# A change to a kernel

A Trainium2 kernel in raw Bass. Each change is traced through the code before it is run; then its result is given, and at the end why.

## The inputs

From the reference program:

~~~python
kernel_name = 'mk_decoder_postln_d1_seqx_r2_bb03a1'
~~~

The reference program's inputs, by name, type and shape:

~~~text
x: float32 [4, 1024, 512]
ctx_1024: float32 [4, 1024, 512]
mask_Bx1xSxS2_ik1: int32 [4, 1, 1024, 1024]
L0_attn_Wq: float32 [512, 512]
L0_attn_bq: float32 [512]
L0_attn_Wk: float32 [512, 512]
L0_attn_bk: float32 [512]
L0_attn_Wv: float32 [512, 512]
L0_attn_bv: float32 [512]
L0_attn_Wf: float32 [512, 512]
L0_attn_bf: float32 [512]
L0_ffn_w_gate: float32 [1536, 512]
L0_ffn_w_up: float32 [1536, 512]
L0_ffn_w_down: float32 [512, 1536]
~~~

## The kernel

This version passes the check below. Parts that the changes do not touch are left out, as marked.

~~~python
from contextlib import ExitStack
import numpy as np
import concourse.bass as bass
from concourse import mybir
F32 = mybir.dt.float32
F16 = mybir.dt.float16
BF16 = mybir.dt.bfloat16
I32 = mybir.dt.int32
ALU = mybir.AluOpType
ACT = mybir.ActivationFunctionType
AX = mybir.AxisListType
RMAX = bass.bass_isa.ReduceOp.max
ds = bass.ds
P = 128
B, S, D = 4, 1024, 512
H, HD = 16, 32
# ... lines 17 to 20 left out
ST = S // P
GT = 512
NG = T // GT
TG = GT // P
# ... lines 25 to 27 left out
BIG = 32768.0
SM = float(1.0 / np.sqrt(HD))
# ... lines 30 to 41 left out
    def sb(self, name, shape, dt):
        return self.ctx.enter_context(self.nc.sbuf_tensor(name, shape, dt))
    def ps(self, name, shape, dt=F32):
        return self.ctx.enter_context(self.nc.psum_tensor(name, shape, dt))
    def sem(self, name):
        self.sems.append(self.nc.alloc_semaphore(name=name))
        return self.sems[-1]
def make_identities(nc, kit):
    c = {}
    c["idf"] = kit.sb("idf", [P, P], F32)
    c["idh"] = kit.sb("idh", [P, P], F16)
    c["idbig"] = kit.sb("idbig", [P, P], F16)
    made = kit.sem("id_made")
    with nc.Block() as block:
        @block.gpsimd
        def _(pool):
# ... lines 58 to 60 left out
            for t, v in (("idf", 1.0), ("idh", 1.0), ("idbig", BIG)):
                nc.gpsimd.affine_select(out=c[t][:], in_=c[t][:], compare_op=ALU.not_equal, fill=v, base=0,
                                        pattern=[[-1, P]], channel_multiplier=1).then_inc(made, 1)
# ... lines 64 to 67 left out
class Turner:
# ... lines 69 to 74 left out
    def turn(self, nc, pe, n, d, src):
        pe.wait_ge(self.lo_done, n + 1)
        for tt in range(TG):
            mm = nc.tensor.transpose(self.bank[d % 2][:, tt * P:(tt + 1) * P], src[:, tt, d * P:(d + 1) * P], self.c["idf"][:])
# ... lines 79 to 85 left out
def split_matmuls(nc, out, terms):
    for n, (a, b) in enumerate(terms):
        mm = nc.tensor.matmul(out, a, b, start=(n == 0), stop=(n == len(terms) - 1))
# ... lines 89 to 92 left out
def preparation_phase(nc, c, x, Wq, bq, Wk, bk, Wv, bv, qk_dram, v_dram, context, k2_dram, v2_dram,
# ... lines 94 to 96 left out
    NW = 3
    with ExitStack() as ctx:
        kit = Kit(nc, ctx)
        sb, sem = kit.sb, kit.sem
# ... lines 101 to 148 left out
        with nc.Block() as block:
# ... lines 150 to 228 left out
            def _(pe):
# ... lines 230 to 232 left out
                with pe.Fori(0, NG // 2) as i:
                    for v in range(2):
                        g = i * 2 + v
                        pe.wait_ge(tr.lo_done, x_bank(g - 1, KT) + 2)
                        for e in ORDER:
# ... lines 238 to 257 left out
                            if kind == "m":
                                pe.wait_ge(m_made, (g * TG + n) * 2 + 2)
                                pe.wait_ge(m_copied, g * TG + n)
                                for k in range(ST):
                                    mm = nc.tensor.transpose(mask_t[:, k, :], nq[n % 2][:, k * P:(k + 1) * P], c["idh"][:])
                                mm.then_inc(m_turned, 1)
                            if kind == "w" and weight_tile(v, n) is not None:
# ... lines 265 to 267 left out
                                for d in range(KT):
                                    mm = nc.tensor.transpose(w_t[:, d, :], wq[k % NW][:, d * P:(d + 1) * P], c["idf"][:])
# ... lines 270 to 315 left out
            def _(dve):
                dve.sem_inc(y_done, 4)
                dve.sem_inc(l_done, 4)
                tr.prime(dve)
                def split_projection(j):
                    src = w32[j]
                    dve.wait_ge(w_in[j], 16 * KT)
                    nc.vector.tensor_scalar(src[:], src[:], WSCALE, None, ALU.mult).then_inc(one, 1)
# ... lines 324 to 328 left out
                    for k in range(KT):
                        dve.wait_ge(one, 2 * TG + j * 5 + 2 + k)
                        mm = nc.vector.tensor_tensor(order(wl[j], k), given(k), order(wh[j], k), ALU.subtract)
                    mm.then_inc(wsplit, 1)
                def quantise(i, k):
# ... lines 334 to 336 left out
                    nc.vector.tensor_reduce(wscale[:], blocks(w[k % NW]), AX.X, ALU.max, apply_absolute_value=True).then_inc(g_steps, 1)
                    dve.wait_ge(g_steps, n * 5 + 1)
                    nc.vector.tensor_scalar(wscale[:], wscale[:], 1.0 / 7.0, 1e-12, ALU.mult, ALU.max).then_inc(g_steps, 1)
# ... lines 340 to 342 left out
                    nc.vector.tensor_tensor(blocks(wr), blocks(w[k % NW]), spread(winv), ALU.mult).then_inc(g_steps, 1)
                    dve.wait_ge(g_steps, n * 5 + 4)
                    nc.vector.tensor_scalar(wr[:], wr[:], MAGIC, -MAGIC, ALU.add, ALU.add).then_inc(g_steps, 1)
                    dve.wait_ge(g_steps, n * 5 + 5)
                    nc.vector.tensor_tensor(blocks(wq[k % NW]), blocks(wr), spread(wscale), ALU.mult).then_inc(g_quant, 1)
                def mask_inputs(g, v, n):
# ... lines 349 to 352 left out
                    nc.vector.tensor_scalar(mb[j][:], m32[j][:], 0.0, -BIG * BIG, ALU.is_equal, ALU.mult).then_inc(m_made, 1)
                    nc.vector.tensor_scalar(nq[j][:], m32[j][:], 0.0, -BIG, ALU.is_equal, ALU.mult).then_inc(m_made, 1)
                for t in (v65, u65):
                    for tt in range(TG):
                        nc.vector.memset(t[:, :, tt, HD:HD + 1], 1.0).then_inc(one, 1)
# ... lines 358 to 362 left out
                with dve.Fori(0, NG // 2) as i:
                    for v in range(2):
                        g = i * 2 + v
                        for e in ORDER:
                            kind, n = e[0], int(e[1:])
                            if kind == "o":
# ... lines 369 to 378 left out
                                else:
# ... lines 380 to 384 left out
                                    nc.vector.scalar_tensor_tensor(out=y32[:, tt], in0=acc[n % 4][:], scalar=1.0 / WSCALE, in1=bvb[:],
                                                                   op0=ALU.mult, op1=ALU.add).then_inc(y_done, 1)
                                    dve.wait_ge(y_done, g * NO + n + 5)
                                    dve.wait_ge(v_out, g * 16)
                                    nc.vector.tensor_copy(v65[:, :, tt, 0:HD], by_head(y32[:, tt])).then_inc(h_done, 1)
# ... lines 390 to 393 left out
                            if kind == "w" and weight_tile(v, n) is not None:
                                k = weight_tile(v, n)
                                dve.wait_ge(g_hi, i * WT + k + 1)
                                nc.vector.scalar_tensor_tensor(out=gl[k % NW][:], in0=w_t[:], scalar=FSCALE, in1=gh[k % NW][:],
                                                               op0=ALU.mult, op1=ALU.subtract).then_inc(g_lo, 1)
            @block.gpsimd
            def _(pool):
                pool.wait_ge(b_in, 16 * 10)
                nc.gpsimd.partition_broadcast(bvb[:], bvr[:]).then_inc(b_all, 1)
                with pool.Fori(0, NG // 2) as i:
                    for v in range(2):
                        g = i * 2 + v
                        for e in ORDER:
                            kind, n = e[0], int(e[1:])
                            if kind == "o":
# ... lines 409 to 412 left out
                                else:
                                    tt = n - 8
                                    nc.gpsimd.tensor_tensor(v65[:, :, tt, HD + 1:VW], by_head(y32[:, tt]),
                                                            v65[:, :, tt, 0:HD], ALU.subtract).then_inc(l_done, 1)
                            if kind == "u":
                                pool.wait_ge(uh_done, g * TG + n + 1)
                                nc.gpsimd.tensor_tensor(u65[:, :, n, HD + 1:VW], by_head(cs[v][:, n]),
                                                        u65[:, :, n, 0:HD], ALU.subtract).then_inc(ul_done, 1)
SLEAD = 19
ELEAD = 6
NQK = 4
NPR = 8
UH = ST
INPUT = tuple(range(ST))
BIG_FIRST = (7, 0, 6, 1, 5, 2, 4, 3), (0, 7, 1, 6, 2, 5, 3, 4)
# ... lines 428 to 440 stand in the diff
        sb = lambda n, s, d: kit.sb(f"{name}_{n}", s, d)
        qa = [sb(f"qa{j}", [P, S], F16) for j in range(NQK)]
        ka = [sb(f"ka{j}", [P, S], F16) for j in range(NQK)]
        vh = [sb(f"vh{j}", [P, ST, VW], F16) for j in range(NQK)]
        p32 = [sb(f"p32_{j}", [P, S], F32) for j in range(NPR)]
# ... lines 446 to 452 stand in the diff
        rden = [sb(f"rden{j}", [P, ST], F32) for j in range(2)]
        ost = sb("ost", [P, ST, HB * HD], F32)
        sc = [kit.ps(f"{name}_sc{j}", [P, S]) for j in range(2)]
        stp = [kit.ps(f"{name}_st{j}", [P, GT]) for j in range(2)]
        ob = [kit.ps(f"{name}_o{j}", [P, ST // 2, VW]) for j in range(2)]
        qk_in = [sem(f"qk_in{j}") for j in range(NQK)]
# ... lines 459 to 465 stand in the diff
        pv_done = sem("pv_done")
        o_read = sem("o_read")
        o_recip, o_half, o_scaled = sem("o_recip"), sem("o_half"), sem("o_scaled")
        o_out = sem("o_out")
        ready = sem("ready")
        stood = sem("stood")
        if causal:
            kc = sb("kc", [P, ST], F32)
# ... lines 474 to 480 stand in the diff
        else:
            mb = [sb(f"mb{j}", [P, S], BF16) for j in range(ST)]
            nm = [sb(f"nm{j}", [P, S], F16) for j in range(ST)]
            mb_in, nm_in = [sem(f"mb_in{j}") for j in range(ST)], [sem(f"nm_in{j}") for j in range(ST)]
        def key_range(n, qt):
            if not causal:
                return 0, S
            return (0, (qt + 1) * P) if n % 2 == 0 else (qt * P, S)
        def query_range(n, kt):
            if not causal:
                return 0, S
            return (kt * P, S) if n % 2 == 0 else (0, (kt + 1) * P)
        def rows_of(u):
            n, k = divmod(u, UH)
            return n, k, (BIG_FIRST[n % 2] if causal else INPUT)[k]
        def keys_of(u):
            n, k = divmod(u, UH)
            return n, k, (BIG_FIRST[1 - n % 2] if causal else INPUT)[k]
        def chunks(n, kt):
# ... lines 500 to 507 stand in the diff
                step(0, t, False)
            with eng.Fori(1, NI - 1) as i:
                for t in range(HB * UH):
                    step(i, t, False)
            for t in range(HB * UH):
                step(NI - 1, t, True)
# ... lines 514 to 521 stand in the diff
            @block.sync
            def _(sp):
                def load_head(i, n):
                    j, row = n % NQK, (i * HB + n) % (B * H) * HD
                    for dst, src, part in ((qa, q_dram[0], 0), (qa, q_dram[0], 1), (qa, q_dram[1], 2),
                                           (ka, k_dram[0], 0), (ka, k_dram[1], 1), (ka, k_dram[0], 2)):
                        sp.dma_start(dst[j][part * HD:(part + 1) * HD, :],
                                     src.rearrange("b r t -> (b r) t")[ds(row, HD), :]).then_inc(qk_in[j], 16)
# ... lines 530 to 538 stand in the diff
                def store(i):
                    sp.wait_ge(o_scaled, i * HB + HB + 1)
                    sp.dma_start(out_dram[ds(i // (H // HB) * S, S), ds(i % (H // HB) * (HB * HD), HB * HD)].rearrange("(t p) n -> p t n", p=P),
                                 ost[:]).then_inc(o_out, 16)
                def load_mb(b, qt):
                    sp.dma_start(mb[qt][:], mb_dram[ds(b * S + qt * P, P), :]).then_inc(mb_in[qt], 16)
                def load_nm(b, kt):
                    sp.dma_start(nm[kt][:], nm_dram.rearrange("b k q -> (b k) q")[ds(b * S + kt * P, P), :]).then_inc(nm_in[kt], 16)
                def step(i, t, last, next_batch=None, first=False):
# ... lines 548 to 576 stand in the diff
                    load_head(0, n)
                    if n < NQK - 1:
                        load_values(0, n)
                    if n == 0 and not causal:
                        for q in range(UH):
                            load_mb(0, q)
                if not causal:
# ... lines 584 to 594 stand in the diff
                for t in range(HB * UH):
                    step(0, t, False, first=True)
                with sp.Fori(1, NB - 1) as i:
                    for t in range(HB * UH):
                        step(i, t, False)
                for t in range(HB * UH):
                    step(NB - 1, t, False, None if causal else 1)
                with sp.Fori(1, B - 1) as b:
# ... lines 603 to 605 left out
                    for t in range(HB * UH):
                        step(b * NB + (NB - 1), t, False, None if causal else b + 1)
                with sp.Fori(NI - NB, NI - 1) as i:
                    for t in range(HB * UH):
                        step(i, t, False)
                for t in range(HB * UH):
                    step(NI - 1, t, True)
                store(NI - 1)
                sp.wait_ge(o_out, 16 * NI)
                for j in range(NQK):
                    sp.wait_ge(qk_in[j], 96 * (NI + 1))
# ... lines 617 to 661 stand in the diff
                        if not causal:
                            mm = nc.tensor.matmul(out[:, 0:w], c["idbig"][:], nm[kt][:, q0:q1], start=False, stop=True)
                        mm.then_inc(chunked, 1)
                        cc += 1
                def values(i, u):
                    n, at, kt = keys_of(u)
# ... lines 668 to 674 stand in the diff
                    for qt in range(a // P, z // P):
                        q = slice(qt * P, (qt + 1) * P)
                        out = ob[qt // 4]
                        first = at == 0 and qt % 4 == 0
                        last_kt = at == max(keys_of(n * UH + k)[1] for k in range(UH)
                                            if query_range(n, keys_of(n * UH + k)[2])[0] <= qt * P < query_range(n, keys_of(n * UH + k)[2])[1])
                        nc.tensor.matmul(out[:, qt % 4, :], high[:, q], vh[n % NQK][:, kt, :], start=first, stop=False, skip_group_check=True)
                        mm = nc.tensor.matmul(out[:, qt % 4, 0:HD + 1], plo[u % NPR][:, q], vh[n % NQK][:, kt, 0:HD + 1],
                                              start=False, stop=last_kt, skip_group_check=True)
# ... lines 684 to 698 stand in the diff
                steps(pe, prologue, step)
            @block.scalar
            def _(act):
                act.sem_inc(expd, 2)
                def exps(i, u):
                    n, at, kt = keys_of(u)
                    act.wait_ge(pv_done, i * (HB * UH) + u - NPR + 1 + PRIME)
                    if causal and at == 0:
                        act.wait_ge(strip_in[n % NQK], (i + n // NQK + 1) * 16)
                    cc = chunks_before(u)
                    for q0, q1 in chunks(n, kt):
                        act.wait_ge(chunked, i * CS + cc + 1)
                        bias = strip[n % NQK][:, S + kt:S + kt + 1] if causal else 0.0
# ... lines 712 to 721 stand in the diff
                        n = t // UH
                        head = i * HB + n
                        act.wait_ge(pv_done, i * (HB * UH) + t + 1 + PRIME)
                        act.wait_ge(o_scaled, head)
                        for j in range(2):
                            nc.scalar.copy(oraw[n % 2][:, 4 * j:4 * j + 4, :], ob[j][:, :, 0:HD + 1]).then_inc(o_half, 1)
                steps(act, prologue, step)
            @block.vector
# ... lines 730 to 755 stand in the diff
                        bias = strip[n % NQK][:, S - w:S] if n % 2 == 0 else strip[n % NQK][:, 0:w]
                    else:
                        if n % HB == 0:
                            dve.wait_ge(mb_in[qt], (i + n // HB) // (H // HB) * 16 + 16)
                        bias = mb[qt][:]
# ... lines 761 to 784 stand in the diff
                    for j in range(2):
                        qs = slice(4 * j, 4 * j + 4)
                        dve.wait_ge(o_half, head * 2 + j + 1)
                        nc.vector.tensor_tensor(osum[n % 2][:, qs, :], ob[j][:, :, HD + 1:VW], oraw[n % 2][:, qs, 0:HD],
                                                ALU.add).then_inc(o_read, 1)
                def scale(i, n):
                    head, m = i * HB + n, n % HB
                    nc.vector.reciprocal(rden[n % 2][:], oraw[n % 2][:, :, HD]).then_inc(o_recip, 1)
# ... lines 793 to 796 left out
                    nc.vector.tensor_tensor(ost[:, :, m * HD:(m + 1) * HD], osum[n % 2][:],
                                            rden[n % 2][:].unsqueeze(2).to_broadcast([P, ST, HD]), ALU.mult).then_inc(o_scaled, 1)
# ... lines 799 to 801 left out
                def step(i, t, last):
# ... lines 803 to 805 left out
                    ahead(i, t + SLEAD, last)
# ... lines 807 to 810 left out
                gather(NI - 1, HB - 1)
                scale(NI - 1, HB - 1)
            @block.gpsimd
# ... lines 814 to 819 stand in the diff
                    for j in range(2):
# ... lines 821 to 836 stand in the diff
                def prologue():
                    if causal:
                        for n in range(H):
                            nc.gpsimd.tensor_scalar(strips[:, n, 0:S], ramp[n % 2][:], slopes[:, n:n + 1], 1.0, ALU.mult, ALU.mult).then_inc(strip_made, 1)
                    for u in range(ELEAD - 1):
                        low(0, u)
                def step(i, t, last):
                    if within(last, t + ELEAD - 1):
                        low(i, t + ELEAD - 1)
                steps(pool, prologue, step)
class Norm:
# ... lines 848 to 856 left out
    def statistics(self, nc, dve, n, j, r):
        nc.vector.bn_stats(self.st[j][:], r).then_inc(self.steps, 1)
        dve.wait_ge(self.steps, n * 3 + 1)
        dve.sem_inc(self.stood, 1)
        nc.vector.bn_aggr(self.mv[j][:], self.st[j][:]).then_inc(self.steps, 1)
        dve.wait_ge(self.steps, n * 3 + 2)
        nc.vector.tensor_scalar(self.mv[j][:, 1:2], self.mv[j][:, 1:2], EPS, None, ALU.add).then_inc(self.steps, 1)
# ... lines 864 to 866 left out
    def scale(self, nc, dve, n, j, out, r):
# ... lines 868 to 870 left out
        return nc.vector.tensor_scalar(out, r, self.mv[j][:, 0:1], self.rs[j][:, 0:1], ALU.subtract, ALU.mult)
def projection_phase(nc, c, attn, x, Wf, bf, x1_dram, q_dram):
    with ExitStack() as ctx:
# ... lines 874 to 877 left out
        at = [kit.sb(f"at{v}", [P, TG, D], F32) for v in range(2)]
# ... lines 879 to 892 left out
        with nc.Block() as block:
            @block.sync
            def _(sp):
                sp.dma_start(at[0][:], token_group(attn, 0)).then_inc(a_in[0], 16)
                for s in range(4):
                    sp.dma_start(w32[s * HD:(s + 1) * HD, :, :],
                                 Wf.rearrange("(r k m e) n -> r m e k n", r=2, m=2, e=HD)[s % 2, s // 2]).then_inc(w_in, 16)
                sp.dma_start(bfr[:], bf.rearrange("(o n) -> o n", o=1)).then_inc(b_in, 16)
                sp.dma_start(xs[0][:], token_group(x, 0)).then_inc(x_in[0], 16)
                sp.dma_start(at[1][:], token_group(attn, 1)).then_inc(a_in[1], 16)
                sp.dma_start(xs[1][:], token_group(x, 1)).then_inc(x_in[1], 16)
                def step(i, last):
                    for v in range(2):
                        g = i * 2 + v
                        sp.wait_ge(tr.turned, g * KT + KT)
                        if not last or v == 0:
                            sp.dma_start(at[v][:], token_group(attn, (g + 2) % NG)).then_inc(a_in[v], 16)
# ... lines 910 to 924 left out
            def _(pool):
# ... lines 926 to 928 left out
                with pool.Fori(0, NG // 2) as i:
                    for v in range(2):
                        pool.wait_ge(x_in[v], i * 16 + 16)
                        for tt in range(TG):
                            nc.gpsimd.tensor_tensor(xs[v][:, tt, :], xs[v][:, tt, :], bfb[:], ALU.add).then_inc(biased, 1)
            @block.tensor
            def _(pe):
# ... lines 936 to 939 left out
                def turn_x1(g, v, tt):
# ... lines 941 to 943 left out
                    for d in range(KT):
                        mm = nc.tensor.transpose(xt[:, d, :], x1[v][:, tt, d * P:(d + 1) * P], c["idf"][:])
                    mm.then_inc(x_turned, 1)
# ... lines 947 to 1016 left out
def second_norm_phase(nc, attn, x1_dram, x2, x2_dram, xmax, loads):
# ... lines 1018 to 1021 left out
    with ExitStack() as ctx:
# ... lines 1023 to 1030 left out
        added, stats, aggregated, root, recip, scaled, maxed, done, stood = (kit.sem(f"s_{n}") for n in (
# ... lines 1032 to 1218 left out
def up_phase(nc, x_dram, scale, wts, gate_dram, sg, isg, y_dram, res, h_dram, ymax, hmax):
    NR = 4
    with ExitStack() as ctx:
# ... lines 1222 to 1227 left out
        qa = [kit.sb(f"v_q{j}", [P, GT], F32) for j in range(NR)]
# ... lines 1229 to 1237 left out
        ready, summed, evicted, ymaxed = (kit.sem(f"v_{n}") for n in ("ready", "summed", "evicted", "ymaxed"))
        added, deq, sig, inc, clipped, prod, hmaxed, done, stood = (kit.sem(f"v_{n}") for n in (
# ... lines 1240 to 1373 left out
def product_phase(nc, h_dram, y_dram, res, ish, isu, o_dram, omax):
# ... lines 1375 to 1377 left out
    with ExitStack() as ctx:
# ... lines 1379 to 1385 left out
        ready, added, cut, prod, maxed, done, stood = (kit.sem(f"j_{n}") for n in ("ready", "added", "cut", "prod", "maxed", "done", "stood"))
# ... lines 1387 to 1478 left out
def down_phase(nc, o_dram, res, so, iso, wd, x2_dram, out):
    with ExitStack() as ctx:
# ... lines 1481 to 1493 left out
        ready, rounded, hi_done, lo_done, summed, added, normed = (kit.sem(f"d_{n}") for n in (
            "ready", "rounded", "hi", "lo", "summed", "added", "normed"))
        wh, wl = wd
        with nc.Block() as block:
# ... lines 1498 to 1524 left out
            def _(pe):
                with pe.Fori(0, NG // 2) as i:
                    for v in range(2):
                        g = i * 2 + v
                        for tt in range(TG):
# ... lines 1530 to 1532 left out
                            for k in range(FT):
                                if tt == 0:
                                    pe.wait_ge(lo_done, g * FT + k + 1)
                                for a, b in ((oh[v], wh), (oh[v], wl), (ol[v], wh)):
                                    mm = nc.tensor.matmul(acc[tt % 2][:], a[:, k, t], b[:, k, :], start=(n == 0), stop=(n == 3 * FT - 1))
                                    n += 1
                            mm.then_inc(summed, 1)
            @block.scalar
            def _(act):
                act.wait_ge(ready, 2)
# ... lines 1543 to 1558 left out
            def _(dve):
                dve.sem_inc(added, 2)
                nc.vector.memset(magic[:], MAGIC).then_inc(ready, 1)
                nc.vector.tensor_scalar(ysc[:], so[:], 1.0 / FSCALE, None, ALU.mult).then_inc(ready, 1)
                dve.wait_ge(ready, 2)
                def split(n0, v, f):
                    dve.wait_ge(rounded, n0 + f + 1)
                    nc.vector.tensor_scalar(oh[v][:, f], r32[f % 3][:], -MAGIC, None, ALU.add).then_inc(hi_done, 1)
                    dve.wait_ge(hi_done, n0 + f + 1)
                    nc.vector.scalar_tensor_tensor(out=ol[v][:, f], in0=r32[f % 3][:], scalar=-MAGIC, in1=oh[v][:, f],
                                                   op0=ALU.add, op1=ALU.subtract).then_inc(lo_done, 1)
                for f in range(FT):
                    split(0, 0, f)
                with dve.Fori(0, NG // 2) as i:
                    for v in range(2):
                        g = i * 2 + v
                        dve.wait_ge(summed, g * TG)
                        for tt in range(TG):
# ... lines 1577 to 1582 left out
                            nc.vector.scalar_tensor_tensor(out=rs[j][:], in0=acc[j][:], scalar=ysc[:, 0:1], in1=xt[j][:],
                                                           op0=ALU.mult, op1=ALU.add).then_inc(added, 1)
# ... lines 1585 to 1617 left out
def decoder_layer(nc, x, context, mask, Wq, bq, Wk, bk, Wv, bv, Wf, bf, w_gate, w_up, w_down, out):
# ... lines 1619 to 1622 left out
    def scratch(name, shape, dt):
        return nc.dram_tensor(name, shape, dt).ap()
    qk_dram = [scratch(f"scr_{n}", [B, D, S], F16) for n in ("q_hi", "q_lo", "k_hi", "k_lo")]
    q2_dram = [scratch(f"scr_q2_{n}", [B, D, S], F16) for n in ("hi", "lo")]
    k2_dram = [scratch(f"scr_k2_{n}", [B, D, S], F16) for n in ("hi", "lo")]
# ... lines 1628 to 1639 stand in the diff
_INS = ["x", "ctx_1024", "mask_Bx1xSxS2_ik1", "L0_attn_Wq", "L0_attn_bq", "L0_attn_Wk", "L0_attn_bk", "L0_attn_Wv",
        "L0_attn_bv", "L0_attn_Wf", "L0_attn_bf", "L0_ffn_w_gate", "L0_ffn_w_up", "L0_ffn_w_down"]
def kernel(**inputs):
    import concourse.bacc as bacc
# ... lines 1644 to 1650 left out
    args.append(nc.dram_tensor("out_0", (B, S, D), F32, kind="ExternalOutput").ap())
# ... lines 1652 to 1654 left out
~~~

## The check

Each version is built for the chip and then run in the instruction-level simulator with its race detector on. The run must end, and the outputs must be finite and agree with the reference within bounds. A version can fail by a data race, a semaphore race, a deadlock, NaN or inf, wrong values, a read of memory that it has not written, or a refusal by the build. The simulator fills memory that was never written with NaN and refuses most reads of bytes that still belong to an earlier tile. The race detector takes semaphore waits and drains, with what follows from them, as order. Queue order serves between TensorE's matmuls and transposes, except in the row-tile case below; on another engine it does not order a compute instruction's write after an earlier compute instruction's read, whatever the distance. It also counts as data races, when nothing orders them, two engines on one PSUM bank and 32-partition quadrant, reads included; two matmuls from different row tiles of one tiling mode into one bank and quadrant; and two Pool instructions in which different Q7 cores both read or both write the same 16 partitions, the cores being counted from each operand's start partition. A wait on an engine's compute instruction covers its earlier compute instructions. Most reads of SBUF or PSUM bytes last written under another tensor's name are refused, padding included.

## Change 1, to the kernel above

~~~diff
--- before.py
+++ after.py
@@ -428,13 +428,9 @@
 SCALE = 2
 HB = 4
 NI = B * H // HB
-SLOTS = B * H * (UH + 1)
+TURN = 4
 PRIME = 3 * UH
-def slot_of_scores(u):
-    return u + max(0, (u - 2) // UH)
-def slot_of_max(n):
-    return min((UH + 1) * n + UH + 2, SLOTS - 1)
-def attention_phase(nc, c, name, causal, q_dram, k_dram, v_dram, out_dram, mb_dram=None, nm_dram=None):
+def attention_phase(nc, c, name, causal, q_dram, k_dram, v_dram, out_dram, mb_dram=None, nm_dram=None, place_dram=None):
     with ExitStack() as ctx:
         kit = Kit(nc, ctx)
         sem = lambda n: kit.sem(f"{name}_{n}")
@@ -446,7 +442,6 @@
         plo = [sb(f"plo{j}", [P, S], F16) for j in range(NPR)]
         junk = [sb(f"junk{j}", [P, S], BF16) for j in range(2)]
         qmax = [sb(f"qmax{j}", [P, ST], F32) for j in range(2)]
-        mneg = [sb(f"mneg{j}", [P, ST], F32) for j in range(2)]
         mrow = [sb(f"mrow{j}", [ST, P], F16) for j in range(NQK)]
         oraw = [sb(f"oraw{j}", [P, ST, HD + 1], F32) for j in range(2)]
         osum = [sb(f"osum{j}", [P, ST, HD], F32) for j in range(2)]
@@ -459,7 +454,7 @@
         mrow_in = [sem(f"mrow_in{j}") for j in range(NQK)]
         v_in = [sem(f"v_in{j}") for j in range(NQK)]
         scored, taken = sem("scored"), sem("taken")
-        negated = sem("negated")
+        row_made = sem("row_made")
         chunked = sem("chunked")
         expd = sem("expd")
         lo_g = sem("lo_g")
@@ -474,7 +469,10 @@
             slopes = sb("slopes", [P, H], F32)
             ramp = [sb(f"ramp{j}", [P, S], F32) for j in range(2)]
             tri = [sb(f"tri{j}", [P, P], F16) for j in range(2)]
-            SW = S + 2 * ST
+            SW = S + ST
+            place = sb("place", [H, S], F16)
+            at_q, own, slope = sb("at_q", [H, S], F32), sb("own", [P, H], F32), sb("slope", [P, 1], F32)
+            placed, place_out, place_in = sem("placed"), sem("place_out"), [sem(f"place_in{j}") for j in range(NQK)]
             strips = sb("strips", [P, H, SW], F32)
             strip = [sb(f"strip{j}", [P, SW], F32) for j in range(NQK)]
             made, strip_made, strip_in = sem("made"), sem("strip_made"), [sem(f"strip_in{j}") for j in range(NQK)]
@@ -500,8 +498,13 @@
             a, b = query_range(n, kt)
             return [(max(a, x), min(b, x + GT)) for x in range(0, S, GT) if x < b and x + GT > a]
         def chunks_before(u):
-            return sum(len(chunks(m // UH, keys_of(m)[2])) for m in range(u))
-        CS = chunks_before(HB * UH)
+            return 1 + sum(len(chunks(m // UH, keys_of(m)[2])) for m in range(u)) + u // UH + (u % UH >= TURN)
+        def chunks_by(u):
+            return chunks_before(u) + len(chunks(u // UH, keys_of(u)[2]))
+        def turn_before(u):
+            return chunks_before(u) - 1
+        CS = chunks_before(HB * UH) - 1
+        KR = 3 * HD + (2 if causal else 1)
         def steps(eng, prologue, step):
             prologue()
             for t in range(HB * UH):
@@ -514,8 +517,6 @@
         def to_finish(i, t, late):
             n, k = divmod(t, UH)
             return n - 1 if k == late and (n > 0 or not isinstance(i, int) or i > 0) else None
-        def max_slot(i, n):
-            return slot_of_max(n) if not isinstance(i, int) else slot_of_max(n + i * HB) - (UH + 1) * HB * i
         def within(last, u):
             return not last or u < HB * UH
         with nc.Block() as block:
@@ -530,9 +531,12 @@
                 def load_values(i, n):
                     sp.dma_start(vh[n % NQK][:], v_dram[ds((i * HB + n) % (B * H), 1)].rearrange("o p t w -> (o p) t w")).then_inc(v_in[n % NQK], 16)
                 def load_max(i, n):
-                    sp.wait_ge(taken, i * (HB * (UH + 1)) + max_slot(i, n) + 3)
+                    sp.wait_ge(row_made, i * HB + n + 1)
                     sp.dma_start(qa[n % NQK][3 * HD:3 * HD + 1, :].rearrange("o (a c) -> o a c", a=ST),
                                  mrow[n % NQK][:]).then_inc(mrow_in[n % NQK], 16)
+                def load_place(i, n):
+                    slot = (i * HB + n) % H
+                    sp.dma_start(qa[n % NQK][3 * HD + 1:3 * HD + 2, :], place_dram[ds(slot, 1), :]).then_inc(place_in[n % NQK], 16)
                 def load_strip(i, n):
                     slot = (i * HB + n) % H
                     sp.dma_start(strip[n % NQK][:], strips[:].rearrange("p n w -> p (n w)")[:, ds(slot * SW, SW)]).then_inc(strip_in[n % NQK], 16)
@@ -548,29 +552,30 @@
                     n, k = divmod(t, UH)
                     if t == SCALE + 2 and not first:
                         store(i - 1)
-                    if k == 0 and within(last, (n + 1) * UH):
-                        load_max(i, n + 1)
+                    if k == UH - 1 and within(last, (n + 2) * UH):
+                        load_max(i, n + 2)
                     if k == 1 and n > 0 or t == 1:
                         sp.wait_ge(pv_done, i * (HB * UH) + n * UH + PRIME)
                         load_values(i, n - 1 + NQK)
                     if k == UH - 3:
-                        sp.wait_ge(chunked, i * CS + chunks_before((n + 1) * UH))
+                        sp.wait_ge(chunked, i * CS + chunks_by((n + 1) * UH - 1))
                         load_head(i, n + NQK)
                         if causal:
-                            sp.wait_ge(expd, i * CS + chunks_before((n + 1) * UH) + 2)
+                            sp.wait_ge(expd, i * CS + chunks_by((n + 1) * UH - 1) + 2)
                             load_strip(i, n + NQK)
+                            load_place(i, n + NQK)
                     if next_batch is not None:
                         q = t + SLEAD - 2 - 3 * UH
                         if 0 <= q < UH:
-                            sp.wait_ge(taken, i * (HB * (UH + 1)) + slot_of_scores(3 * UH + q) + 3)
+                            sp.wait_ge(taken, i * (HB * UH) + 3 * UH + q + 3)
                             load_mb(next_batch, q)
                         q = t + ELEAD - 2 - 3 * UH
                         if 0 <= q < UH and t < HB * UH - 1:
-                            sp.wait_ge(chunked, i * CS + chunks_before(3 * UH + q + 1))
+                            sp.wait_ge(chunked, i * CS + chunks_by(3 * UH + q))
                             load_nm(next_batch, q)
                         if t == HB * UH - 1:
                             for q in range(t + ELEAD - 2 - 3 * UH, UH):
-                                sp.wait_ge(chunked, i * CS + chunks_before(3 * UH + q + 1))
+                                sp.wait_ge(chunked, i * CS + chunks_by(3 * UH + q))
                                 load_nm(next_batch, q)
                 sp.wait_ge(ready, NQK)
                 for n in range(NQK):
@@ -584,11 +589,18 @@
                     for q in range(UH):
                         load_nm(0, q)
                 if causal:
-                    sp.wait_ge(ready, NQK + 2 * H)
+                    sp.wait_ge(ready, NQK + H)
                     for n in range(NQK):
                         sp.wait_ge(strip_made, n + 1)
                         load_strip(0, n)
+                if causal:
+                    sp.wait_ge(placed, 3)
+                    sp.dma_start(place_dram, place[:]).then_inc(place_out, 16)
+                    sp.wait_ge(place_out, 16)
+                    for n in range(NQK):
+                        load_place(0, n)
                 load_max(0, 0)
+                load_max(0, 1)
                 if causal:
                     sp.wait_ge(strip_made, H)
                 NB = H // HB
@@ -617,45 +629,47 @@
                     sp.wait_ge(v_in[j], 16 * (NI + 1 if j < NQK - 1 else NI))
                     if causal:
                         sp.wait_ge(strip_in[j], 16 * (NI + 1))
+                        sp.wait_ge(place_in[j], 16 * (NI + 1))
             @block.tensor
             def _(pe):
                 def scores(i, u):
                     n, at, qt = rows_of(u)
-                    j, slot = n % NQK, slot_of_scores(u)
+                    j, slot = n % NQK, u
                     if at == 0:
                         pe.wait_ge(qk_in[j], (i + n // NQK + 1) * 96)
-                    pe.wait_ge(taken, i * (HB * (UH + 1)) + slot + 1)
+                    pe.wait_ge(taken, i * (HB * UH) + slot + 1)
                     k0, k1 = key_range(n, qt)
                     for k in range(k0, k1, GT):
                         w = min(GT, k1 - k)
                         mm = nc.tensor.matmul(sc[slot % 2][:, k - k0:k - k0 + w], qa[j][0:3 * HD, qt * P:(qt + 1) * P],
                                               ka[j][0:3 * HD, k:k + w], start=True, stop=True)
                     mm.then_inc(scored, 1)
-                def turn_max(i, n, slot):
-                    pe.wait_ge(taken, i * (HB * (UH + 1)) + slot + 1)
-                    pe.wait_ge(negated, i * HB + n + 1 + 2)
-                    nc.tensor.transpose(sc[slot % 2][0:ST, 0:P], mneg[n % 2][:], c["idf"][:]).then_inc(scored, 1)
+                def turn_max(i, n, cc):
+                    pe.wait_ge(taken, i * (HB * UH) + (n + 1) * UH + 2)
+                    pe.wait_ge(expd, i * CS + cc + 1)
+                    nc.tensor.transpose(stp[cc % 2][0:ST, 0:P], qmax[n % 2][:], c["idf"][:]).then_inc(chunked, 1)
                 def ahead(i, u, last):
-                    if u >= UH + 2 and u % UH == 2:
-                        n = u // UH - 1
-                        if within(last, n * UH):
-                            turn_max(i, n, max_slot(i, n))
                     if within(last, u):
                         scores(i, u)
+                def late_max(i, u, last):
+                    if u % UH == TURN and within(last, (u // UH + 1) * UH):
+                        turn_max(i, u // UH + 1, turn_before(u))
                 def key_scores(i, u):
                     n, at, kt = keys_of(u)
                     j = n % NQK
                     if at == 0:
                         pe.wait_ge(mrow_in[j], (i + n // NQK + 1) * 16)
+                        if causal:
+                            pe.wait_ge(place_in[j], (i + n // NQK + 1) * 16)
                     if not causal and n % HB == 0:
                         pe.wait_ge(nm_in[kt], (i + n // HB) // (H // HB) * 16 + 16)
                     cc = chunks_before(u)
                     for q0, q1 in chunks(n, kt):
                         pe.wait_ge(expd, i * CS + cc + 1)
                         w, out = q1 - q0, stp[cc % 2]
-                        lhs = ka[j][0:3 * HD + 1, kt * P:(kt + 1) * P]
+                        lhs = ka[j][0:KR, kt * P:(kt + 1) * P]
                         diag = causal and q0 <= kt * P < q1
-                        mm = nc.tensor.matmul(out[:, 0:w], lhs, qa[j][0:3 * HD + 1, q0:q1], start=True, stop=causal)
+                        mm = nc.tensor.matmul(out[:, 0:w], lhs, qa[j][0:KR, q0:q1], start=True, stop=causal)
                         if diag:
                             d = kt * P - q0
                             mm = nc.tensor.matmul(out[:, d:d + P], c["idbig"][:], tri[n % 2][:], start=False, stop=True, skip_group_check=True)
@@ -668,7 +682,7 @@
                     if at == 0:
                         pe.wait_ge(v_in[n % NQK], i * 16 + 16)
                         pe.wait_ge(o_read, (i * HB + n) * 2 + 2)
-                    pe.wait_ge(expd, i * CS + chunks_before(u + 1) + 2)
+                    pe.wait_ge(expd, i * CS + chunks_by(u) + 2)
                     pe.wait_ge(lo_g, i * (HB * UH) + u + 1)
                     a, z = query_range(n, kt)
                     high = p32[u % NPR][:].bitcast(BF16).rearrange("p (q h) -> p q h", h=2)[:, :, 1]
@@ -684,15 +698,18 @@
                     mm.then_inc(pv_done, 1)
                     return mm
                 if causal:
-                    pe.wait_ge(made, 9 + H)
+                    pe.wait_ge(made, 10 + H)
                 pe.wait_ge(ready, NQK)
                 def prologue():
                     for u in range(SLEAD):
                         ahead(0, u, False)
+                    turn_max(0, 0, 0)
                     for u in range(ELEAD):
+                        late_max(0, u, False)
                         key_scores(0, u)
                 def step(i, t, last):
                     ahead(i, t + SLEAD, last)
+                    late_max(i, t + ELEAD, last)
                     if within(last, t + ELEAD):
                         key_scores(i, t + ELEAD)
                     values(i, t)
@@ -712,10 +729,22 @@
                         nc.scalar.activation(p32[u % NPR][:, q0:q1], stp[cc % 2][:, 0:q1 - q0], ACT.Exp,
                                              bias=bias, scale=SM).then_inc(expd, 1)
                         cc += 1
+                def max_row(i, n, cc):
+                    act.wait_ge(chunked, i * CS + cc + 1)
+                    act.wait_ge(mrow_in[n % NQK], (i + n // NQK) * 16)
+                    nc.scalar.mul(mrow[n % NQK][:], stp[cc % 2][0:ST, 0:P], -1.0 / BIG).then_inc(expd, 1)
+                    act.wait_ge(expd, i * CS + cc + 3)
+                    act.sem_inc(row_made, 1)
+                def late_max(i, u, last):
+                    if u % UH == TURN and within(last, (u // UH + 1) * UH):
+                        max_row(i, u // UH + 1, turn_before(u))
                 def prologue():
+                    max_row(0, 0, 0)
                     for u in range(ELEAD):
+                        late_max(0, u, False)
                         exps(0, u)
                 def step(i, t, last):
+                    late_max(i, t + ELEAD, last)
                     if within(last, t + ELEAD):
                         exps(i, t + ELEAD)
                     if t % UH == UH - 1:
@@ -730,26 +759,29 @@
             def _(dve):
                 dve.sem_inc(taken, 2)
                 dve.sem_inc(pv_done, PRIME)
-                dve.sem_inc(negated, 2)
                 dve.sem_inc(o_scaled, 1)
                 dve.sem_inc(o_read, 2)
                 for j in range(NQK):
-                    nc.vector.memset(ka[j][3 * HD:3 * HD + 1, :], BIG).then_inc(ready, 1)
+                    nc.vector.memset(ka[j][3 * HD:KR, :], BIG).then_inc(ready, 1)
                 if causal:
-                    dve.wait_ge(made, 9 + H)
+                    dve.wait_ge(made, 10 + H)
                     for n in range(H):
-                        nc.vector.tensor_scalar(strips[:, n, S:S + ST], kc[:], slopes[:, n:n + 1], SM, ALU.mult, ALU.mult).then_inc(ready, 1)
-                        nc.vector.tensor_scalar(strips[:, n, S + ST:SW], kc[:], slopes[:, n:n + 1], -1.0 / BIG, ALU.mult, ALU.mult).then_inc(ready, 1)
+                        nc.vector.tensor_scalar(strips[:, n, S:SW], kc[:], slopes[:, n:n + 1], SM, ALU.mult, ALU.mult).then_inc(ready, 1)
+                    nc.vector.tensor_tensor(own[:], slopes[:], c["idf"][:, 0:H], ALU.mult).then_inc(placed, 1)
+                    dve.wait_ge(placed, 1)
+                    nc.vector.tensor_reduce(slope[:], own[:], AX.X, ALU.add).then_inc(placed, 1)
+                    dve.wait_ge(placed, 2)
+                    nc.vector.tensor_scalar(place[:], at_q[:], slope[0:H, :], -1.0 / BIG, ALU.mult, ALU.mult).then_inc(placed, 1)
                 def maxima(i, u):
                     n, at, qt = rows_of(u)
-                    slot = slot_of_scores(u)
+                    slot = u
                     k0, k1 = key_range(n, qt)
                     w = k1 - k0
-                    done = i * (HB * (UH + 1)) + slot
+                    done = i * (HB * UH) + slot
                     dve.wait_ge(scored, done + 1)
                     dve.wait_ge(taken, done + 1)
-                    if at == 0:
-                        dve.wait_ge(negated, i * HB + n + 1)
+                    if at == 0 and (n > 1 or not isinstance(i, int) or i > 0):
+                        dve.wait_ge(row_made, i * HB + n - 1)
                     if causal:
                         if at == 0:
                             dve.wait_ge(strip_in[n % NQK], (i + n // NQK + 1) * 16)
@@ -761,24 +793,9 @@
                     dve.sem_inc(stood, 1)
                     nc.vector.tensor_tensor_reduce(junk[slot % 2][:, 0:w], sc[slot % 2][:, 0:w], bias, 1.0, -3e38,
                                                    ALU.add, ALU.max, qmax[n % 2][:, qt:qt + 1]).then_inc(taken, 1)
-                    if at == UH - 1:
-                        dve.wait_ge(taken, done + 3)
-                        if causal:
-                            nc.vector.scalar_tensor_tensor(out=mneg[n % 2][:], in0=qmax[n % 2][:], scalar=-1.0 / BIG,
-                                                           in1=strip[n % NQK][:, S + ST:SW], op0=ALU.mult, op1=ALU.add).then_inc(negated, 1)
-                        else:
-                            nc.vector.tensor_scalar(mneg[n % 2][:], qmax[n % 2][:], -1.0 / BIG, None, ALU.mult).then_inc(negated, 1)
-                def max_row(i, n, slot):
-                    dve.wait_ge(scored, i * (HB * (UH + 1)) + slot + 1)
-                    dve.wait_ge(mrow_in[n % NQK], (i + n // NQK) * 16)
-                    nc.vector.tensor_copy(mrow[n % NQK][:], sc[slot % 2][0:ST, 0:P]).then_inc(taken, 1)
                 def ahead(i, u, last):
                     if within(last, u):
                         maxima(i, u)
-                    if u >= UH + 1 and u % UH == 1:
-                        n = u // UH - 1
-                        if within(last, n * UH):
-                            max_row(i, n, max_slot(i, n))
                 def gather(i, n):
                     head = i * HB + n
                     dve.wait_ge(o_scaled, head)
@@ -814,6 +831,7 @@
             def _(pool):
                 if causal:
                     nc.gpsimd.iota(kc[:], pattern=[[P, ST]], base=-S // 2, channel_multiplier=1, allow_small_or_imprecise_dtypes=True).then_inc(made, 1)
+                    nc.gpsimd.iota(at_q[:], pattern=[[1, S]], base=-S // 2, channel_multiplier=0, allow_small_or_imprecise_dtypes=True).then_inc(made, 1)
                     for n in range(H):
                         s = 24.0 ** (-(n // 2 + 1) / (H // 2)) / SM
                         nc.gpsimd.memset(slopes[:, n:n + 1], s if n % 2 == 0 else -s).then_inc(made, 1)
@@ -821,16 +839,16 @@
                         nc.gpsimd.memset(tri[j][:], 0.0).then_inc(made, 1)
                         nc.gpsimd.iota(ramp[j][:], pattern=[[1, S]], base=(P - S, 0)[j], channel_multiplier=-1,
                                        allow_small_or_imprecise_dtypes=True).then_inc(made, 1)
-                    pool.wait_ge(made, 5 + H)
+                    pool.wait_ge(made, 6 + H)
                     for j, sign in enumerate((-1, 1)):
                         nc.gpsimd.affine_select(out=ramp[j][:], in_=ramp[j][:], compare_op=ALU.is_ge, fill=sign * 4.5e9,
                                                 base=sign * (P - S, 0)[j], pattern=[[sign, S]], channel_multiplier=-sign).then_inc(made, 1)
                         nc.gpsimd.affine_select(out=tri[j][:], in_=tri[j][:], compare_op=ALU.is_ge, fill=-BIG,
                                                 base=0, pattern=[[-sign, P]], channel_multiplier=sign).then_inc(made, 1)
-                    pool.wait_ge(made, 9 + H)
+                    pool.wait_ge(made, 10 + H)
                 def low(i, u):
                     n, at, kt = keys_of(u)
-                    pool.wait_ge(expd, i * CS + chunks_before(u + 1) + 2)
+                    pool.wait_ge(expd, i * CS + chunks_by(u) + 2)
                     q = slice(*query_range(n, kt))
                     high = p32[u % NPR][:].bitcast(BF16).rearrange("p (q h) -> p q h", h=2)[:, :, 1]
                     nc.gpsimd.tensor_tensor(plo[u % NPR][:, q], p32[u % NPR][:, q], high[:, q], ALU.subtract).then_inc(lo_g, 1)
@@ -1628,12 +1646,13 @@
     v_dram, v2_dram = scratch("scr_v", [B * H, P, ST, VW], F16), scratch("scr_v2", [B * H, P, ST, VW], F16)
     mb_dram, nm_dram = scratch("scr_mb", [T, S], BF16), scratch("scr_nm", [B, S, S], F16)
     w_dram = [scratch(f"scr_w_{n}", [3 * FT, P, KT * P], F16) for n in ("hi", "lo")]
+    place_dram = scratch("scr_place", [H, S], F16)
     attn, attn2, x1_dram = (scratch(n, [T, D], F32) for n in ("scr_attn", "scr_attn2", "scr_x1"))
     with ExitStack() as ctx:
         c = make_identities(nc, Kit(nc, ctx))
         preparation_phase(nc, c, x, Wq, bq, Wk, bk, Wv, bv, qk_dram, v_dram, context, k2_dram, v2_dram,
                           mask, mb_dram, nm_dram, (w_gate, w_up, w_down), w_dram)
-        attention_phase(nc, c, "self", True, qk_dram[0:2], qk_dram[2:4], v_dram, attn)
+        attention_phase(nc, c, "self", True, qk_dram[0:2], qk_dram[2:4], v_dram, attn, place_dram=place_dram)
         projection_phase(nc, c, attn, x, Wf, bf, x1_dram, q2_dram)
         attention_phase(nc, c, "cross", False, q2_dram, k2_dram, v2_dram, attn2, mb_dram, nm_dram)
         feed_forward(nc, c, attn2, x1_dram, w_dram, scratch, out)
~~~

### Trace

1. Hunks in order.
 - Constants: the slot helpers go, `TURN = 4` arrives, and `attention_phase` takes `place_dram`.
 - Buffers: `mneg` goes; semaphore `negated` becomes `row_made`.
 - Causal buffers: `place`, `at_q`, `own`, `slope`, and semaphores `placed`, `place_out`, `place_in`. `SW` shrinks to `S + ST`.
 - Chunk numbering: the turned maxima now take numbers in the `chunked`/`expd` sequence on banks `stp`. `chunks_by`, `turn_before`, new `CS`, `KR`.
 - SP: `load_max` waits on `row_made` and is called two heads ahead. `load_place` writes row 97 of `qa`. Waits are rescaled.
 - PE: `scores` uses slot `u`; `turn_max` writes `stp` from `qmax`; `late_max`; contraction of `KR` rows; the prologue calls `turn_max(0, 0, 0)`.
 - ACT: `max_row` makes `mrow` from `stp` and increments `row_made`.
 - DVE: builds `place`; `maxima` waits on `row_made`; negation and `max_row` are removed.
 - Pool: `iota` into `at_q`, counts of `made` raised by one. `decoder_layer`: scratch `scr_place`.

2. Setup counts. `made` receives kc 1, at_q 1, slopes H, tri 2, ramp 2, that is 6+H, then four `affine_select`, that is 10+H. The waits `6 + H` and `10 + H` agree. `own`, `slope` and `place` follow each other on DVE with waits `placed` 1 and 2, so each reads landed data. SP waits `placed, 3` before the store and `place_out, 16` before the first `load_place`, which is the completion wait the Trainium skill's DMA page asks for between dependent DMAs. `ready` gives NQK + H; SP waits for that. Closed.

3. Values of the new row. `own` is `slopes` times the first H columns of the identity, so `slope[p]` is head p's slope for p < 16. `place[p, q] = (q - 512) * slope / -BIG`, the term that `kc` used to give per query. `ka[j][3 * HD:KR, :]` is BIG in rows 96 and 97 for causal and row 96 otherwise. The rounding in F16 is a shift shared by all keys of a query, so the softmax does not see it. Closed.

4. SBUF space. Growth is `place` 2048 B, `at_q` 4096 B, `own` 64 B, and small pieces, less 512 B from `strips`, 128 B from `strip` and 64 B from `mneg`. About 5.4 KiB more. The causal buffers printed add up to roughly 177 KiB, taking `VW` as 65, well under the 208 KiB usable. Closed.

5. Operands of the new instructions. The transpose reads `qmax` F32 [128, 8] and writes `stp[cc % 2][0:ST, 0:P]` F32 in one bank. `nc.scalar.mul` reads PSUM partitions 0 to 7 and writes SBUF F16. ScalarE may read PSUM, and the narrow write is to SBUF. Legal.

6. Chunk parity. Causal: 12 chunks per head for both parities, 48 for four heads, plus 4 turns: `CS` = 52, even. Cross: 64 + 4 = 68, even. `cc % 2` therefore alternates across trips. For u = 3 to 4: `chunks_by(3)` = 1 + sum, the turn has that index, `chunks_before(4)` is one more. Closed.

7. Does `qmax[n % 2]` get overwritten before its turn? `dve.wait_ge(row_made, i * HB + n - 1)` makes head n wait for the rows of heads 0 to n-2. The memory is protected. Whether that wait can always be met needs the prologue, run next.

8. Prologue by hand, i = 0.
 PE runs `for u in range(SLEAD): ahead(0, u, False)`, with `SLEAD = 19`, so `scores` for u = 0 to 18, and only then `turn_max(0, 0, 0)`.
 `scores` waits `taken, i * (HB * UH) + slot + 1`, with slot = u. For u = 18 the value is 19.
 `taken` starts from `dve.sem_inc(taken, 2)` and gains 1 per `tensor_tensor_reduce ... .then_inc(taken, 1)`. The value 19 needs 17 maxima, u = 0 to 16.
 `maxima(0, 16)`: n = 2, at = 0. The guard `at == 0 and (n > 1 or ...)` is true, so DVE waits `row_made >= 0 * 4 + 2 - 1 = 1`.

9. Who can raise `row_made` to 1? Only `act.sem_inc(row_made, 1)` in `max_row`. ACT's prologue begins with `max_row(0, 0, 0)`, which waits `chunked >= 1`. The first increment of `chunked` is the transpose of `turn_max(0, 0, 0)`, since `key_scores` comes later still on PE. PE reaches that transpose only after `scores(0, 18)`.
 The cycle: PE at scores 18 waits for maxima 16; DVE at maxima 16 waits for `row_made`; ACT waits for `chunked`; the transpose that gives it stands behind scores 18 on PE.

10. Can anything break the cycle? `row_made` is given no priming, unlike the removed `negated`, which had `dve.sem_inc(negated, 2)`. `taken` is primed by 2 only, and the removed DVE `max_row` increment is no longer there. Is the bound off by one? Scores 17 waits `taken >= 18`, met by maxima 0 to 15, so scores 17 issues. Scores 18 needs one more, and maxima 16 is the first of head 2. The PE wait is on the PE queue and holds all later PE work. The cycle holds with real numbers and does not depend on timing.

11. The steady state for comparison. Head n's maxima begin at step t = 8n - 19, and the row of head n-2 is turned at t = 8(n-3) + 4 - 6 = 8n - 26. That order is sound; only the prologue places head 0's turn too late.

12. The last trip. PE and ACT both call `late_max(i, 28, True)` at t = 22. `within(True, 32)` is false, so the turn is skipped, yet `chunks_before(28)` counts it through `u % UH >= TURN`. Let C be that value plus i·CS. Real chunks before it number C - 1, so after the first chunk of u = 28 `chunked` is C, while ACT waits for C + 1. PE's second chunk waits `expd >= C + 2`, with at most C + 1 reached. A second deadlock, never reached because of the first.

13. SP side. `load_max(0, 0)` waits `row_made >= 1` and also stops there, which adds no further route to `chunked`. `place_in` gets one load per buffer in the prologue and one per trip, NI + 1 in total, matching the final wait. `load_place` follows the wait on all chunks of the old head, so row 97 is free. No race is seen before the stop: the `stp` banks are guarded by `expd` and `chunked`.

14. Weighing. The first fault met is the prologue cycle of step 9 in the causal phase, certain on every schedule. The skipped turn of step 12 ranks second. No race, missing write or illegal operand was found ahead of them. The forecast is a deadlock, with PE at scores 18, DVE at maxima 16 and ACT at its first `max_row`.

Verdict before the run: it deadlocks (chance of passing: 2 in 100).

### Result

The version deadlocked.

~~~text
DeadlockException: Deadlock detected!
simulate(): machine quiescent with 21 timeline(s) still parked — deadlock:
  core 0 I-2499: parked on SemWait { wait: SyncWait { sync_type: semaphore, id: 115, ant_name: Some("self_row_made"), wait_mode: sem_ge_imm, wait_value: Some(1), wait_reg: None }, receive_overhead_ns: 0 }
  core 0 I-3581: parked on SemWait { wait: SyncWait { sync_type: semaphore, id: 114, ant_name: Some("self_taken"), wait_mode: sem_ge_imm, wait_value: Some(19), wait_reg: None }, receive_overhead_ns: 29 }
  core 0 I-5577: parked on SemWait { wait: SyncWait { sync_type: semaphore, id: 116, ant_name: Some("self_chunked"), wait_mode: sem_ge_imm, wait_value: Some(1), wait_reg: None }, receive_overhead_ns: 4 }
  core 0 I-6381: parked on SemWait { wait: SyncWait { sync_type: semaphore, id: 115, ant_name: Some("self_row_made"), wait_mode: sem_ge_imm, wait_value: Some(1), wait_reg: None }, receive_overhead_ns: 11 }
  core 0 I-7012: parked on SemWait { wait: SyncWait { sync_type: semaphore, id: 117, ant_name: Some("self_expd"), wait_mode: sem_ge_imm, wait_value: Some(5), wait_reg: None }, receive_overhead_ns: 35 }
[cut]
~~~

## Trying a fix

Steps 8 and 9 found it: self_taken 19 is PE at scores 18, self_row_made 1 is the wait of DVE and SP, self_chunked 1 is ACT, and self_expd 5 is Pool's low(0, 0). Step 12's skipped turn needs its own cure, since chunks_before counts it.

~~~diff
--- before.py
+++ after.py
@@ -645,6 +645,6 @@
                                               ka[j][0:3 * HD, k:k + w], start=True, stop=True)
                     mm.then_inc(scored, 1)
-                def turn_max(i, n, cc):
-                    pe.wait_ge(taken, i * (HB * UH) + (n + 1) * UH + 2)
+                def turn_max(i, n, cc, last=False):
+                    pe.wait_ge(taken, i * (HB * UH) + (n if last and n == HB else n + 1) * UH + 2)
                     pe.wait_ge(expd, i * CS + cc + 1)
                     nc.tensor.transpose(stp[cc % 2][0:ST, 0:P], qmax[n % 2][:], c["idf"][:]).then_inc(chunked, 1)
@@ -653,6 +653,6 @@
                         scores(i, u)
                 def late_max(i, u, last):
-                    if u % UH == TURN and within(last, (u // UH + 1) * UH):
-                        turn_max(i, u // UH + 1, turn_before(u))
+                    if u % UH == TURN and within(last, u):
+                        turn_max(i, u // UH + 1, turn_before(u), last)
                 def key_scores(i, u):
                     n, at, kt = keys_of(u)
@@ -703,6 +703,7 @@
                 def prologue():
                     for u in range(SLEAD):
+                        if u == UH + 2:
+                            turn_max(0, 0, 0)
                         ahead(0, u, False)
-                    turn_max(0, 0, 0)
                     for u in range(ELEAD):
                         late_max(0, u, False)
@@ -737,5 +738,5 @@
                     act.sem_inc(row_made, 1)
                 def late_max(i, u, last):
-                    if u % UH == TURN and within(last, (u // UH + 1) * UH):
+                    if u % UH == TURN and within(last, u):
                         max_row(i, u // UH + 1, turn_before(u))
                 def prologue():
~~~

Head 0 is turned before scores 10, when maxima 0 to 7 can all finish, so ACT frees maxima 16. On the last trip a spare turn keeps the count: PE waits for 32 maxima, rereads qmax[0], and ACT rewrites mrow[0] after mrow_in reaches 64. That row is never loaded, and no buffer is added. The remaining risk is a fault in the causal place row or in a left-out line, neither of which has run yet. Chance of passing: 80 in 100.

The patched version passed the check.

The run confirms that the patched version, which was not run on a chip, ends and agrees with the reference. The patch cures the prologue cycle and adds no wait there: scores 9 already needs `taken` 10. It costs one spare transpose and one spare multiply in each attention phase. "after mrow_in reaches 64" is false: `NI = B * H // HB` is 16, so the last wait is 256. "neither of which has run yet" is too strong: in the failing run DVE and SP stopped on `self_row_made` 1 after the lines that build `place` and issue its first loads, though no matmul had used the row. The last-trip hunks were not tested alone.

## Why change 1 failed

The deciding rule comes from the code: an engine stops at an unmet wait, and the only increment that could meet it stands behind another engine's stopped work. The waits are semaphore waits in the program, so a chip would hang too (not run). Before the change PE turned head 0 inside `ahead`, just before scores 10, and DVE's reuse wait was on `negated`, which DVE raised itself. Turns had no number among the chunks.

The trace in hindsight. The forecast was right, by the true cause. Steps 8 to 10 decided it, and the recount of 17 maxima plus 2 holds.

Step 12 also recounts: u = 28 has two chunks, and the skipped turn leaves each count one short. The failing run never reached it, so that fault was not seen in a run; the patched version issues the turn.

Step 4 took `VW` as 65 from outside the printed constants; the slice `HD + 1:VW` receiving HD columns supports it. The failing run left the numerics of `place` open; the patched version, which leaves those lines as they were, agrees with the reference within bounds.

To carry over. When a producer's step moves to another engine and a new wait makes a later head depend on it, unroll the prologue in queue order and check that the producing instruction does not stand behind work needing that head. When turns share a numbered sequence with chunks, check that the last trip issues every number the count includes.
